# Reordering work across ScalarE, VectorE and GpSimd in the software-pipelined two-layer graph attention loop

A Trainium2 kernel in raw Bass, reviewed for correctness before it was run.

## The reference

~~~python
import numpy as np
import jax
import jax.numpy as jnp
def _softmax(x, axis=-1):
    return jax.nn.softmax(x, axis=axis)
def _gelu(x):
    return jax.nn.gelu(x, approximate=True)
def _silu(x):
    return jax.nn.silu(x)
def _sigmoid(x):
    return jax.nn.sigmoid(x)
def _layernorm(x, axis=-1, eps=1e-5):
    m = jnp.mean(x, axis=axis, keepdims=True)
    v = jnp.var(x, axis=axis, keepdims=True)
    return (x - m) / jnp.sqrt(v + eps)
def _scatter_add(tgt, idx, src, axis=0):
    return tgt.at[idx].add(src)
def _segment_sum(src, seg, n):
    return jax.ops.segment_sum(src, seg, n)
kernel_name = 'mk_adj_seq_d2_adj_512_8e23d1'
def setup_inputs(seed: int = 0):
    np.random.seed(seed)
    _w = jnp.asarray
    def _rec_inputs():
        import jax
        import jax.numpy as jnp
        _gk = jax.random.key(seed)
        x = -0.0005207 + 1.001 * jax.random.normal(jax.random.fold_in(_gk, 1), (128, 128, 512), jnp.float32)
        _w = (1.0 + jnp.arange(128, dtype=jnp.float32)) ** -0.5
        _w = _w / _w.mean()
        _pij = jnp.clip(0.125 * _w[:, None] * _w[None, :], 0.0, 1.0)
        _a = jax.random.uniform(jax.random.fold_in(_gk, 2), (128, 128, 128)) < _pij
        _a = jnp.logical_or(_a, jnp.swapaxes(_a, -1, -2))
        _a = jnp.logical_or(_a, jnp.eye(128, dtype=bool))
        _af = _a.astype(jnp.float32)
        _af = _af * jax.random.uniform(jax.random.fold_in(_gk, 3), (128, 128, 128), jnp.float32, 0.05, 1)
        adj = _af
        return x, adj
    x, adj = _rec_inputs()
    def _L0_gnn_setup():
        import jax, jax.numpy as jnp
        import numpy as np
        NUM_HEADS = 8
        EPS = 1e-09
        key = jax.random.key(seed)
        ks = jax.random.split(key, 8)
        B, N, D = (2, 2048, 512)
        s = 1.0 / np.sqrt(D)
        x = jax.random.normal(ks[0], (B, N, D), dtype=jnp.float32)
        adjacency = jax.random.uniform(ks[1], (B, N, N), dtype=jnp.float32)
        W_q = jax.random.normal(ks[2], (D, D), dtype=jnp.float32) * s
        W_k = jax.random.normal(ks[3], (D, D), dtype=jnp.float32) * s
        W_v = jax.random.normal(ks[4], (D, D), dtype=jnp.float32) * s
        b_q = jnp.zeros((D,), jnp.float32)
        b_k = jnp.zeros((D,), jnp.float32)
        b_v = jnp.zeros((D,), jnp.float32)
        w_g = jax.random.normal(ks[5], (2 * D,), dtype=jnp.float32) * (1.0 / np.sqrt(2 * D))
        b_g = jnp.zeros((), jnp.float32)
        return {'x': x, 'adjacency': adjacency, 'W_q': W_q, 'b_q': b_q, 'W_k': W_k, 'b_k': b_k, 'W_v': W_v, 'b_v': b_v, 'w_g': w_g, 'b_g': b_g}
    _L0_gnn_all = _L0_gnn_setup()
    _L0_gnn_in = {k: v for k, v in _L0_gnn_all.items() if k in ('W_q', 'b_q', 'W_k', 'b_k', 'W_v', 'b_v', 'w_g', 'b_g', )}
    del _L0_gnn_all
    def _L1_gnn_setup():
        import jax, jax.numpy as jnp
        import numpy as np
        import math
        EMBED = 512
        DFF = 512
        B, N = (8, 2048)
        key = jax.random.key(seed)
        ks = jax.random.split(key, 8)
        node_fts = jax.random.normal(ks[0], (B, N, EMBED), dtype=jnp.float32)
        rel_edges = jax.random.randint(ks[1], (B, N, N), 0, 2).astype(jnp.float32)
        s = 1.0 / math.sqrt(EMBED)
        Wq = jax.random.normal(ks[2], (EMBED, DFF), dtype=jnp.float32) * s
        bq = jnp.zeros((DFF,), dtype=jnp.float32)
        Wk = jax.random.normal(ks[3], (EMBED, DFF), dtype=jnp.float32) * s
        bk = jnp.zeros((DFF,), dtype=jnp.float32)
        Wc = jax.random.normal(ks[4], (EMBED, EMBED), dtype=jnp.float32) * s
        gamma = jnp.ones((EMBED,), dtype=jnp.float32)
        beta = jnp.zeros((EMBED,), dtype=jnp.float32)
        return {'node_fts': node_fts, 'rel_edges': rel_edges, 'Wq': Wq, 'bq': bq, 'Wk': Wk, 'bk': bk, 'Wc': Wc, 'gamma': gamma, 'beta': beta}
    _L1_gnn_all = _L1_gnn_setup()
    _L1_gnn_in = {k: v for k, v in _L1_gnn_all.items() if k in ('Wq', 'bq', 'Wk', 'bk', 'Wc', 'gamma', 'beta', )}
    del _L1_gnn_all
    return {
        "x": x,
        "adj": adj,
        "L0_gnn_W_q": _L0_gnn_in["W_q"],
        "L0_gnn_b_q": _L0_gnn_in["b_q"],
        "L0_gnn_W_k": _L0_gnn_in["W_k"],
        "L0_gnn_b_k": _L0_gnn_in["b_k"],
        "L0_gnn_W_v": _L0_gnn_in["W_v"],
        "L0_gnn_b_v": _L0_gnn_in["b_v"],
        "L0_gnn_w_g": _L0_gnn_in["w_g"],
        "L0_gnn_b_g": _L0_gnn_in["b_g"],
        "L1_gnn_Wq": _L1_gnn_in["Wq"],
        "L1_gnn_bq": _L1_gnn_in["bq"],
        "L1_gnn_Wk": _L1_gnn_in["Wk"],
        "L1_gnn_bk": _L1_gnn_in["bk"],
        "L1_gnn_Wc": _L1_gnn_in["Wc"],
        "L1_gnn_gamma": _L1_gnn_in["gamma"],
        "L1_gnn_beta": _L1_gnn_in["beta"],
    }
def reference(x, adj, L0_gnn_W_q, L0_gnn_b_q, L0_gnn_W_k, L0_gnn_b_k, L0_gnn_W_v, L0_gnn_b_v, L0_gnn_w_g, L0_gnn_b_g, L1_gnn_Wq, L1_gnn_bq, L1_gnn_Wk, L1_gnn_bk, L1_gnn_Wc, L1_gnn_gamma, L1_gnn_beta):
    import jax
    import jax.numpy as jnp
    def _L0_gnn_ref(x, adjacency, W_q, b_q, W_k, b_k, W_v, b_v, w_g, b_g):
        import jax, jax.numpy as jnp
        import numpy as np
        NUM_HEADS = 8
        EPS = 1e-09
        B, N, D = x.shape
        H = NUM_HEADS
        hd = D // H
        Q = (x @ W_q + b_q).reshape(B, N, H, hd)
        K = (x @ W_k + b_k).reshape(B, N, H, hd)
        V = (x @ W_v + b_v).reshape(B, N, H, hd)
        scores = jnp.einsum('bihd,bjhd->bhij', Q, K) / jnp.sqrt(jnp.float32(hd))
        a = x @ w_g[:D]
        c = x @ w_g[D:]
        soul_bias = a[:, :, None] + c[:, None, :] + b_g
        scores = scores + (soul_bias + jnp.log(adjacency + EPS))[:, None, :, :]
        attn = jax.nn.softmax(scores, axis=-1)
        out = jnp.einsum('bhij,bjhd->bihd', attn, V).reshape(B, N, D)
        return out + x
    def _L1_gnn_ref(node_fts, rel_edges, Wq, bq, Wk, bk, Wc, gamma, beta):
        import jax, jax.numpy as jnp
        import numpy as np
        import math
        EMBED = 512
        DFF = 512
        B, N = (8, 2048)
        denom = math.sqrt(DFF)
        q = node_fts @ Wq + bq
        k = node_fts @ Wk + bk
        scores = jnp.einsum('bod,bid->boi', q, k) / denom
        mask = rel_edges == 0
        scores = jnp.where(mask, -1e+18, scores)
        attn = jax.nn.softmax(scores, axis=2)
        attn = jnp.where(mask, 0.0, attn)
        ctx = jnp.einsum('boi,bie->boe', attn, node_fts) @ Wc
        x = node_fts + ctx
        mu = jnp.mean(x, axis=-1, keepdims=True)
        var = jnp.mean(jnp.square(x - mu), axis=-1, keepdims=True)
        out = (x - mu) * jax.lax.rsqrt(var + 1e-05) * gamma + beta
        return out
    x = _L0_gnn_ref(x, adj, L0_gnn_W_q, L0_gnn_b_q, L0_gnn_W_k, L0_gnn_b_k, L0_gnn_W_v, L0_gnn_b_v, L0_gnn_w_g, L0_gnn_b_g)
    x = _L1_gnn_ref(x, adj, L1_gnn_Wq, L1_gnn_bq, L1_gnn_Wk, L1_gnn_bk, L1_gnn_Wc, L1_gnn_gamma, L1_gnn_beta)
    return x
_drawn_inputs = setup_inputs
def setup_inputs(seed=0):
    import zlib
    import numpy as np
    out = dict(_drawn_inputs(seed))
    spreads = {'L0_gnn_b_q': (0.0, 0.274),
     'L0_gnn_b_k': (0.0, 0.8),
     'L0_gnn_b_v': (0.0, 0.1),
     'L1_gnn_bq': (0.0, 0.305),
     'L1_gnn_bk': (0.0, 0.8),
     'L1_gnn_gamma': (1.0, 0.2),
     'L1_gnn_beta': (0.0, 0.1)}
    factors = {}
    for name, (base, spread) in spreads.items():
        noise = np.random.default_rng([zlib.crc32(name.encode()), seed]).standard_normal(out[name].shape)
        drawn = base * np.exp(spread * noise) if base else spread * noise
        out[name] = jnp.asarray(drawn.astype(out[name].dtype))
    for name, factor in factors.items():
        out[name] = (out[name] * factor).astype(out[name].dtype)
    return out
~~~

## The kernel before

This version passed the check below.

Parts that the change does not touch are left out, as marked.

~~~python
from collections import namedtuple
from contextlib import ExitStack
import concourse.bass as bass
from concourse import mybir
P = 128
GRAPHS = 128
D = 512
HEADS = 8
HD = D // HEADS
C = D // P
GG = 4
NG = GRAPHS // GG
COLS = GG * P
PAIR = 2 * GG
HALF = PAIR // 2
EPS_ADJ = 1e-9
EPS_LN = 1e-5
MASKED = 1e18
SCALE0 = float(HD) ** -0.5
SCALE1 = float(D) ** -0.5
BIG = 3.0e38
Iteration = namedtuple("Iteration", "t u p par l0 l1 second nxt")
def gnn_program(nc, xT, x, adj, wq, wk, wv, wqT1, wkT1, wc, bq0, bk0, bv0, wg, bg, bq1, bk1,
# ... lines 24 to 27 left out
    ALU = mybir.AluOpType
    ACT = mybir.ActivationFunctionType
    AX = mybir.AxisListType
    adj_v = adj.rearrange("g i j -> i g j")
    with ExitStack() as ctx:
        def sb(name, shape, dt=f32):
            return ctx.enter_context(nc.sbuf_tensor(name, shape, dt))
        def sem(name):
            return ctx.enter_context(nc.semaphore(name))
# ... lines 37 to 88 left out
        bank = [ctx.enter_context(nc.psum_tensor(f"bank{i}", [P, 512], f32)) for i in range(8)]
        PER = dict(pe_q=4, pe_k=4, pe_cb=1, pe_s=8, pe_t=8, pe_v=4, pe_pv=4, pe_g=4, pe_x=4, pe_sa=1,
# ... lines 91 to 135 left out
        def iterations(eng, body):
            def step(p, par, **kinds):
                t = 2 * p + par
                body(Iteration(**{**dict(t=t, u=t - 1, p=p, par=par, l0=True, l1=True, second=False,
                                         nxt=True), **kinds}))
            step(0, 0, l1=False)
            step(0, 1, second=True)
            with eng.Fori(1, NG // 2 - 1) as p:
                step(p, 0)
                step(p, 1)
            step(NG // 2 - 1, 0)
            step(NG // 2 - 1, 1, nxt=False)
            step(NG // 2, 0, l0=False, nxt=False)
        block = ctx.enter_context(nc.Block())
        @block.sync
        def _(sp):
# ... lines 152 to 185 left out
            def body(it):
                t, u = it.t, it.u
                if it.nxt:
                    if it.l1:
                        sp.wait_ge(s["dve_pv"], nth("dve_pv", u, 3))
                    else:
                        sp.wait_ge(s_wlo, 1)
                    load_xT(t + 1, 1 - it.par)
                    for g in range(2):
                        sp.wait_ge(s["dve_a"], nth("dve_a", t, g + 2))
                        load_xn(t + 1, g)
                    if it.l1:
                        sp.wait_ge(s["dve_mask"], nth("dve_mask", u))
                    load_adj(t + 1, 1 - it.par)
# ... lines 200 to 202 left out
                if it.nxt:
                    for g in range(2, 4):
                        sp.wait_ge(s["dve_a"], nth("dve_a", t + 1, g - 2))
                        load_xn(t + 1, g)
                if it.l1:
                    for g in range(GG):
                        store(g)
# ... lines 210 to 213 left out
        def _(pe):
# ... lines 215 to 239 left out
            def project_q(t, c):
                hi_lo(bank[0][:, :], w_cols("q", c), act_cols(x_hi, x_lo)).then_inc(s["pe_q"], 1)
            def v(t, g, first, second):
                if g < 2 and not first and not second:
                    pe.wait_ge(s["dve_res"], nth("dve_res", t - 2, g + 2))
                if g < 2 and second:
                    pe.wait_ge(s["dve_v"], nth("dve_v", t - 1, g + 2))
                if g >= 2:
# ... lines 248 to 282 left out
            def body(it):
                t, u = it.t, it.u
                first, second, last = not it.l1, it.second, not it.l0
                if not last:
                    if first:
# ... lines 288 to 303 left out
                    if first:
                        pe.wait_ge(s_wlo, 7)
                    v(t, 0, first, second)
                if not first:
                    pe.wait_ge(s["dve_pv"], nth("dve_pv", u, 2))
                    pe.wait_ge(s["act_pt"], nth("act_pt", u, 5))
                    turn(u, 3)
                if not last:
                    v(t, 1, first, second)
                if not first:
                    pv(u, 3, 6)
                if not last:
                    scores(t, 0)
                    v(t, 2, first, second)
                    v(t, 3, first, second)
                    project_k(t, 1)
                    project_q(t, 1)
                def gw(c):
                    if c < 2:
# ... lines 323 to 326 left out
                        if c == 0:
                            pe.wait_ge(s["dve_x1"], nth("dve_x1", u, 3))
                            if second:
                                pe.wait_ge(s_wlo, 8)
                    else:
# ... lines 332 to 440 left out
                    pe.wait_ge(s["dve_pv"], nth("dve_pv", t, 0))
                    pe.wait_ge(s["dve_pv"], nth("dve_pv", t, 1))
                    turn(t, 2)
                if not first:
                    cx(3, 3)
                if not last:
                    scores(t, 3)
                    pv(t, 2, 6)
            iterations(pe, body)
        @block.scalar
        def _(act):
            act.wait_ge(s_wld["q"], 16)
            nc.scalar.activation(w_hi["q"][:, :, :], xT_land[1][:, :, :], ACT.Copy, scale=-SCALE0)\
              .then_inc(s_whi, 1)
            act.wait_ge(s_wld["k"], 16)
            nc.scalar.activation(w_hi["k"][:, :, :], v_sb[:, :, :], ACT.Copy).then_inc(s_whi, 1)
            def x_hi_chunk(par, c):
                nc.scalar.activation(x_hi[:, c, :], xT_land[par][:, c, :], ACT.Copy).then_inc(s["act_x"], 1)
            act.wait_ge(s_xT[0], 16)
            for c in range(C):
                x_hi_chunk(0, c)
            act.wait_ge(s_wld["v"], 32)
            for i in range(2):
                op = nc.scalar.activation(w_hi["v"][:, 2 * i:2 * i + 2, :].rearrange("p a b -> p (a b)"),
                                          flat(probsT[i]), ACT.Copy)
            op.then_inc(s_whi, 1)
            for d in range(C):
                act.wait_ge(s_m, d + 1)
                nc.scalar.activation(w_hi["m"][:, d, :], bank[m_banks[d]][:, :], ACT.Copy, scale=-SCALE1)\
                  .then_inc(s_whi, 1)
            act.wait_ge(s_cst, 1)
            act.wait_ge(s_zero, 1)
            def log_adj(t, loads, par):
                act.wait_ge(s_adj[par], 16 * loads)
                nc.scalar.activation(ln_adj[:, :, :], adj_sb[par][:, :, :], ACT.Ln,
                                     bias=eps_c).then_inc(s["act_ln"], 1)
            log_adj(0, 1, 0)
            def k_high(t, c):
                act.wait_ge(s["pe_k"], nth("pe_k", t, c))
                for e in range(2):
                    r = slice(e * HD, (e + 1) * HD)
                    op = nc.scalar.activation(k_hi[r, :, e * P:(e + 1) * P],
                                              bank[1][r, :].rearrange("p (g j) -> p g j", g=GG),
                                              ACT.Identity, bias=bk0_c[r, c:c + 1])
                op.then_inc(s["act_k"], 1)
            def q_high(t, c):
                act.wait_ge(s["pe_q"], nth("pe_q", t, c))
                nc.scalar.activation(q_hi[:, :], bank[0][:, :], ACT.Identity,
                                     bias=nbq0_c[:, c:c + 1]).then_inc(s["act_q"], 1)
            def exps(t, c):
                for h in range(2):
                    act.wait_ge(s["dve_max"], nth("dve_max", t, 2 * c + h))
                    for k in range(h * HALF, (h + 1) * HALF):
                        op = nc.scalar.activation(probs[:, k, :], probs[:, k, :], ACT.Exp,
                                                  bias=nmax[:, k:k + 1], scale=-1.0,
                                                  accum_out=sums[:, k:k + 1])
                    op.then_inc(s["act_exp"], 1)
            def turned(t, c):
                for h in range(2):
                    act.wait_ge(s["pe_t"], nth("pe_t", t, 2 * c + h))
                    nc.scalar.activation(probsT[c % 2][:, h * HALF:(h + 1) * HALF, :]
                                         .rearrange("p a b -> p (a b)"),
                                         bank[6 + h][:, :], ACT.Copy).then_inc(s["act_pt"], 1)
            def x1hi(t, c):
                act.wait_ge(s["dve_pv"], nth("dve_pv", t, c))
                nc.scalar.activation(x1_hi[:, c, :], x1T[:, c, :], ACT.Copy).then_inc(s["act_x1"], 1)
            def body(it):
                t, u = it.t, it.u
                def g_out(c):
                    act.wait_ge(s["pe_g"], nth("pe_g", u, c))
                    nc.scalar.activation(g_sb[c % 2][:, :], bank[2 + c % 2][:, :], ACT.Identity,
                                         bias=u1_c[:, c:c + 1]).then_inc(s["act_g"], 1)
                def x1_out(g):
                    act.wait_ge(s["pe_x"], nth("pe_x", u, g))
                    if not it.second:
                        act.wait_ge(s_out[g], 16 * u)
                    nc.scalar.activation(x1n[:, g, :], bank[1][:, :], ACT.Copy).then_inc(s["act_x1n"], 1)
                def y_out(g):
                    act.wait_ge(s["pe_y"], nth("pe_y", u, g))
                    nc.scalar.activation(y_hi[g % 2][:, :], bank[y_bank(g)][:, :], ACT.Copy)\
                      .then_inc(s["act_y"], 1)
                def norm(g):
                    act.wait_ge(s["pool_nmr"], nth("pool_nmr", u, g))
                    nc.scalar.activation(x1n[:, g, :], x1n[:, g, :], ACT.Identity,
                                         bias=lnst[:, g, 3:4], scale=lnst[:, g, 2:3]).then_inc(s["act_nrm"], 1)
                if it.l0:
                    k_high(t, 0)
                    q_high(t, 0)
                if it.l1:
                    turned(u, 3)
                    x1hi(u, 3)
                if it.l0:
                    exps(t, 0)
                    k_high(t, 1)
                    q_high(t, 1)
                if it.l1:
                    g_out(0)
                    x1_out(0)
                    g_out(1)
                    x1_out(1)
                if it.l0:
                    turned(t, 0)
                if it.l1:
                    g_out(2)
                    x1_out(2)
                    g_out(3)
                    x1_out(3)
                if it.l0:
                    exps(t, 1)
                if it.l1:
                    act.wait_ge(s["dve_max1"], nth("dve_max1", u))
                    for g in range(GG):
                        op = nc.scalar.activation(att1[:, g, :], att1[:, g, :], ACT.Exp,
                                                  bias=nmax1[:, g:g + 1], scale=-1.0,
                                                  accum_out=sums1[:, g:g + 1])
                    op.then_inc(s["act_exp1"], 1)
                    y_out(0)
                    y_out(1)
                if it.l0:
                    k_high(t, 2)
                if it.l1:
                    act.wait_ge(s["pe_tp"], nth("pe_tp", u))
                    nc.scalar.activation(flat(att1T_hi), bank[5][:, :], ACT.Copy).then_inc(s["act_tp"], 1)
                if it.l0:
                    q_high(t, 2)
                    turned(t, 1)
                if it.l1:
                    y_out(2)
                    norm(0)
                    y_out(3)
                    norm(1)
                if not it.l1:
                    act.wait_ge(s_wld["c"], 16)
                    nc.scalar.activation(w_hi["c"][:, :, :], x1T[:, :, :], ACT.Copy).then_inc(s_whi, 1)
                if it.l0:
                    x1hi(t, 0)
                    exps(t, 2)
                    x1hi(t, 1)
                    k_high(t, 3)
                    q_high(t, 3)
                if it.nxt:
                    act.wait_ge(s["pe_q"], nth("pe_q", t, C - 1))
                    act.wait_ge(s_xT[1 - it.par], 16 * (it.p + 1 + it.par))
                    x_hi_chunk(1 - it.par, 0)
                    x_hi_chunk(1 - it.par, 1)
                if it.l0:
                    turned(t, 2)
                if it.nxt:
                    x_hi_chunk(1 - it.par, 2)
                    x_hi_chunk(1 - it.par, 3)
                if it.l0:
                    exps(t, 3)
                    x1hi(t, 2)
                if it.l1:
                    norm(2)
                    norm(3)
                if it.nxt:
                    act.wait_ge(s["dve_b"], nth("dve_b", t))
                    log_adj(t + 1, it.p + 1 + it.par, 1 - it.par)
            iterations(act, body)
        @block.vector
        def _(dve):
            nc.vector.memset(eps_c, EPS_ADJ)
            nc.vector.memset(eps1_c, EPS_LN)
            nc.vector.memset(minus_c, -1.0)
            nc.vector.memset(half_c, -0.5).then_inc(s_half, 1)
            dve.wait_ge(s_whi, 1)
            nc.vector.scalar_tensor_tensor(out=flat(w_lo["q"]), in0=flat(xT_land[1]), scalar=-SCALE0,
                                           in1=flat(w_hi["q"]).bitcast(f32), op0=ALU.mult,
                                           op1=ALU.subtract).then_inc(s_wlo, 1)
            dve.wait_ge(s_whi, 2)
            nc.vector.tensor_tensor(flat(w_lo["k"]), flat(v_sb), flat(w_hi["k"]).bitcast(f32),
                                    ALU.subtract).then_inc(s_wlo, 1)
            def x_low_chunk(t, par, c):
                dve.wait_ge(s["act_x"], nth("act_x", t, c))
                nc.vector.tensor_tensor(x_lo[:, c, :], xT_land[par][:, c, :], x_hi[:, c, :].bitcast(f32),
                                        ALU.subtract).then_inc(s["dve_x"], 1)
            for c in range(C):
                x_low_chunk(0, 0, c)
            dve.wait_ge(s_const, 16 * 8)
            nc.vector.tensor_scalar(nbq0_c, bq0_c, -SCALE0, None, ALU.mult)
            nc.vector.tensor_scalar(nbg_c, bg_c, -1.0, None, ALU.mult)
            dve.wait_ge(s_whi, 3)
            for i in range(2):
                half = slice(2 * i, 2 * i + 2)
                op = nc.vector.tensor_tensor(w_lo["v"][:, half, :].rearrange("p a b -> p (a b)"),
                                             flat(probsT[i]),
                                             w_hi["v"][:, half, :].rearrange("p a b -> p (a b)").bitcast(f32),
                                             ALU.subtract)
            op.then_inc(s_wlo, 1)
            for d in range(C):
                dve.wait_ge(s_whi, 4 + d)
                nc.vector.scalar_tensor_tensor(out=w_lo["m"][:, d, :], in0=bank[m_banks[d]][:, :],
                                               scalar=-SCALE1,
                                               in1=w_hi["m"][:, d, :].bitcast(f32), op0=ALU.mult,
                                               op1=ALU.subtract).then_inc(s_wlo, 1)
            dve.wait_ge(s_m, C + 1)
            nc.vector.tensor_scalar(v1_b[:, :], bank[4][:, :], -SCALE1, None, ALU.mult)
            nc.vector.tensor_scalar(r0_c, bank[5][:, 0:1], -SCALE1, None, ALU.mult)
            nc.vector.tensor_scalar(u1_c, bank[5][:, 1:1 + C], -SCALE1, None, ALU.mult).then_inc(s_cst, 1)
            dve.wait_ge(s_cst, 1)
            dve.wait_ge(s_zero, 1)
            def carry_wait(semaphore, value, word):
                dve.wait_ge(semaphore, value)
                nc.vector.memset(carrier[0:1, word:word + 1], 0.0)
            def k_low(t, c):
                dve.wait_ge(s["act_k"], nth("act_k", t, c))
                for e in range(2):
                    r = slice(e * HD, (e + 1) * HD)
                    op = nc.vector.scalar_tensor_tensor(
                        out=k_lo[r, :, e * P:(e + 1) * P],
                        in0=bank[1][r, :].rearrange("p (g j) -> p g j", g=GG), scalar=bk0_c[r, c:c + 1],
                        in1=k_hi[r, :, e * P:(e + 1) * P].bitcast(f32), op0=ALU.add, op1=ALU.subtract)
                op.then_inc(s["dve_k"], 1)
            def q_low(t, c):
                dve.wait_ge(s["act_q"], nth("act_q", t, c))
                nc.vector.scalar_tensor_tensor(out=q_lo[:, :], in0=bank[0][:, :], scalar=nbq0_c[:, c:c + 1],
                                               in1=q_hi[:, :].bitcast(f32), op0=ALU.add,
                                               op1=ALU.subtract).then_inc(s["dve_q"], 1)
            def v_out(t, g):
                dve.wait_ge(s["pe_v"], nth("pe_v", t, g))
                nc.vector.tensor_tensor(v_sb[:, g, :], bank[2 + g % 2][:, :], bv_b[:, :], ALU.add)\
                  .then_inc(s["dve_v"], 1)
            def bias(t):
                dve.wait_ge(s["pe_cb"], nth("pe_cb", t))
                dve.wait_ge(s["act_ln"], nth("act_ln", t))
                for g in range(GG):
                    op = nc.vector.scalar_tensor_tensor(out=bias0[:, g, :], in0=bank[5][:, g * P:(g + 1) * P],
                                                        scalar=a_c[:, g:g + 1], in1=ln_adj[:, g, :],
                                                        op0=ALU.add, op1=ALU.subtract)
                op.then_inc(s["dve_b"], 1)
            def maxima(t, c):
                for h in range(2):
                    if c == 0 and h == 0:
                        dve.wait_ge(s["dve_b"], nth("dve_b", t))
                    carry_wait(s["pe_s"], nth("pe_s", t, 2 * c + h), 2 * c + h)
                    for k in range(h * HALF, (h + 1) * HALF):
                        op = nc.vector.tensor_tensor_reduce(
                            out=probs[:, k, :], in0=bank[4 + h][:, (k % HALF) * P:(k % HALF + 1) * P],
                            in1=bias0[:, k // 2, :], scale=1.0, scalar=BIG, op0=ALU.add, op1=ALU.min,
                            accum_out=nmax[:, k:k + 1])
                    op.then_inc(s["dve_max"], 1)
            def recips(t, c):
                for h in range(2):
                    dve.wait_ge(s["act_exp"], nth("act_exp", t, 2 * c + h))
                    half = slice(h * HALF, (h + 1) * HALF)
                    nc.vector.reciprocal(rcp[:, half], sums[:, half]).then_inc(s["dve_rcp"], 1)
            def residual0(t, c, b, par):
                dve.wait_ge(s["pe_pv"], nth("pe_pv", t, c))
                nc.vector.tensor_tensor(x1T[:, c, :], bank[b][:, :], xT_land[par][:, c, :], ALU.add)\
                  .then_inc(s["dve_pv"], 1)
            def x1lo(t, c):
                dve.wait_ge(s["act_x1"], nth("act_x1", t, c))
                nc.vector.tensor_tensor(x1_lo[:, c, :], x1T[:, c, :], x1_hi[:, c, :].bitcast(f32),
                                        ALU.subtract).then_inc(s["dve_x1"], 1)
            def gates(t, graphs):
                for g in graphs:
                    dve.wait_ge(s_xn[g % 2], 16 * (2 * t + 1 + g // 2))
                    if g > 0:
                        dve.wait_ge(s["dve_a"], nth("dve_a", t, g - 1))
                    nc.vector.tensor_tensor_reduce(out=scratch[:, :], in0=xn[g % 2][:, :], in1=wg1_b[:, :],
                                                   scale=-1.0, scalar=nbg_c, op0=ALU.mult, op1=ALU.add,
                                                   accum_out=a_c[:, g:g + 1])
                    nc.vector.tensor_tensor_reduce(out=xn[g % 2][:, :], in0=xn[g % 2][:, :], in1=wg2_b[:, :],
                                                   scale=-1.0, scalar=0.0, op0=ALU.mult, op1=ALU.add,
                                                   accum_out=c_c[:, g:g + 1]).then_inc(s["dve_a"], 1)
            gates(0, range(GG))
            def body(it):
                t, u = it.t, it.u
                def row_terms(g):
                    dve.wait_ge(s["act_x1n"], nth("act_x1n", u, g))
                    if g > 0:
                        dve.wait_ge(s["dve_r"], nth("dve_r", u, g - 1))
                    elif it.nxt:
                        dve.wait_ge(s["dve_a"], nth("dve_a", t + 1, 1))
                    else:
                        dve.wait_ge(s["dve_a"], nth("dve_a", NG - 1, 3))
                    nc.vector.tensor_tensor_reduce(out=scratch[:, :], in0=x1n[:, g, :], in1=v1_b[:, :],
                                                   scale=1.0, scalar=r0_c, op0=ALU.mult, op1=ALU.add,
                                                   accum_out=r_c[:, g:g + 1]).then_inc(s["dve_r"], 1)
                def masked_scores():
                    par_u = 1 - it.par
                    dve.wait_ge(s["dve_r"], nth("dve_r", u, 3))
                    nc.vector.tensor_scalar(flat(mask), flat(adj_sb[par_u]), 0.0, None, ALU.not_equal)
                    nc.vector.tensor_scalar(scratch[:, :], flat(adj_sb[par_u]), 0.0, MASKED, ALU.is_equal,
                                            ALU.mult).then_inc(s["dve_mask"], 1)
                    dve.wait_ge(s["dve_mask"], nth("dve_mask", u))
                    dve.wait_ge(s["pe_sa"], nth("pe_sa", u))
                    for g in range(GG):
                        op = nc.vector.scalar_tensor_tensor(out=att1[:, g, :],
                                                            in0=bank[0][:, g * P:(g + 1) * P],
                                                            scalar=r_c[:, g:g + 1], in1=mask[:, g, :],
                                                            op0=ALU.add, op1=ALU.mult)
                    op.then_inc(s["dve_sa"], 1)
                    dve.wait_ge(s["dve_sa"], nth("dve_sa", u))
                    nc.vector.tensor_tensor(flat(att1), flat(att1), scratch[:, :], ALU.add)\
                      .then_inc(s["dve_sub"], 1)
                    dve.wait_ge(s["dve_sub"], nth("dve_sub", u))
                    nc.vector.tensor_reduce(nmax1, att1[:, :, :], AX.X, ALU.min).then_inc(s["dve_max1"], 1)
                def attention1():
                    dve.wait_ge(s["act_exp1"], nth("act_exp1", u))
                    nc.vector.reciprocal(rcp1, sums1).then_inc(s["dve_rcp1"], 1)
                    dve.wait_ge(s["dve_rcp1"], nth("dve_rcp1", u))
                    for g in range(GG):
                        op = nc.vector.scalar_tensor_tensor(out=att1[:, g, :], in0=att1[:, g, :],
                                                            scalar=rcp1[:, g:g + 1], in1=mask[:, g, :],
                                                            op0=ALU.mult, op1=ALU.mult)
                    op.then_inc(s["dve_att1"], 1)
                def att1T_low():
                    dve.wait_ge(s["act_tp"], nth("act_tp", u))
                    nc.vector.tensor_tensor(flat(att1T_lo), bank[5][:, :], flat(att1T_hi).bitcast(f32),
                                            ALU.subtract).then_inc(s["dve_tp"], 1)
                def y_low(g):
                    dve.wait_ge(s["act_y"], nth("act_y", u, g))
                    nc.vector.tensor_tensor(y_lo[g % 2][:, :], bank[y_bank(g)][:, :],
                                            y_hi[g % 2][:, :].bitcast(f32), ALU.subtract)\
                      .then_inc(s["dve_y"], 1)
                def residual1(g, b):
                    dve.wait_ge(s["pe_ctx"], nth("pe_ctx", u, g))
                    nc.vector.tensor_tensor(x1n[:, g, :], bank[b][:, :], x1n[:, g, :], ALU.add)\
                      .then_inc(s["dve_res"], 1)
                    dve.wait_ge(s["dve_res"], nth("dve_res", u, g))
                    nc.vector.bn_stats(bnst[:, :], x1n[:, g, :]).then_inc(s["dve_bn"], 1)
                    carry_wait(s["dve_bn"], nth("dve_bn", u, g), 2 * C + g)
                    nc.vector.bn_aggr(lnst[:, g, 0:2], bnst[:, :]).then_inc(s["dve_mean"], 1)
                if it.l0:
                    k_low(t, 0)
                    q_low(t, 0)
                    bias(t)
                if it.l1:
                    residual0(u, 3, 6, 1 - it.par)
                if it.l0:
                    v_out(t, 0)
                    v_out(t, 1)
                if it.l1:
                    x1lo(u, 3)
                if it.l0:
                    maxima(t, 0)
                    v_out(t, 2)
                    v_out(t, 3)
                    recips(t, 0)
                    k_low(t, 1)
                    q_low(t, 1)
                if it.nxt:
                    dve.wait_ge(s["dve_a"], nth("dve_a", t, 3))
                    gates(t + 1, (0, 1))
                if it.l1:
                    for g in range(GG):
                        row_terms(g)
                if it.l0:
                    maxima(t, 1)
                if it.l1:
                    masked_scores()
                if it.l0:
                    recips(t, 1)
                if it.l1:
                    attention1()
                    y_low(0)
                    y_low(1)
                if it.l0:
                    k_low(t, 2)
                if it.l1:
                    att1T_low()
                if it.l0:
                    q_low(t, 2)
                if it.nxt:
                    gates(t + 1, (2,))
                if it.l1:
                    residual1(0, 2)
                    residual1(1, 3)
                    y_low(2)
                if it.nxt:
                    gates(t + 1, (3,))
                if it.l1:
                    y_low(3)
                if not it.l1:
                    dve.wait_ge(s_whi, 8)
                    nc.vector.tensor_tensor(flat(w_lo["c"]), flat(x1T), flat(w_hi["c"]).bitcast(f32),
                                            ALU.subtract).then_inc(s_wlo, 1)
                    dve.wait_ge(s_wlo, 8)
                if it.l0:
                    residual0(t, 0, 6, it.par)
                    maxima(t, 2)
                    residual0(t, 1, 7, it.par)
                    x1lo(t, 0)
                    x1lo(t, 1)
                    recips(t, 2)
                    k_low(t, 3)
                    q_low(t, 3)
                if it.nxt:
                    for c in range(C):
                        x_low_chunk(t + 1, 1 - it.par, c)
                if it.l0:
                    maxima(t, 3)
                    residual0(t, 2, 6, it.par)
                if it.l1:
                    residual1(2, 2)
                if it.l0:
                    recips(t, 3)
                if it.l1:
                    residual1(3, 3)
                if it.l0:
                    x1lo(t, 2)
            iterations(dve, body)
        @block.gpsimd
        def _(pool):
            nc.gpsimd.memset(k_hi[:, :, :].bitcast(f32), 0.0)
            nc.gpsimd.memset(k_lo[:, :, :].bitcast(f32), 0.0).then_inc(s_zero, 1)
            pool.wait_ge(s_half, 1)
            def probabilities(t, c):
                for h in range(2):
                    half = slice(h * HALF, (h + 1) * HALF)
                    pool.wait_ge(s["dve_rcp"], nth("dve_rcp", t, 2 * c + h))
                    nc.gpsimd.tensor_tensor(probs[:, half, :], probs[:, half, :],
                                            rcp[:, half].unsqueeze(2).to_broadcast([P, HALF, P]), ALU.mult)\
                        .then_inc(s["pool_p"], 1)
            def body(it):
                t, u = it.t, it.u
                def sigma(g):
                    pool.wait_ge(s["dve_mean"], nth("dve_mean", u, g))
                    nc.gpsimd.tensor_tensor(lnst[:, g, 0:1], lnst[:, g, 0:1], minus_c, ALU.mult)
                    nc.gpsimd.tensor_tensor(lnst[:, g, 3:4], lnst[:, g, 1:2], eps1_c, ALU.add)\
                        .then_inc(s["pool_eps"], 1)
                    pool.wait_ge(s["pool_eps"], nth("pool_eps", u, g))
                    nc.gpsimd.tensor_tensor(lnst[:, g, 2:3], lnst[:, g, 3:4], half_c, ALU.pow)\
                        .then_inc(s["pool_rstd"], 1)
                    pool.wait_ge(s["pool_rstd"], nth("pool_rstd", u, g))
                    nc.gpsimd.tensor_tensor(lnst[:, g, 3:4], lnst[:, g, 0:1], lnst[:, g, 2:3], ALU.mult)\
                        .then_inc(s["pool_nmr"], 1)
                def affine(g):
                    pool.wait_ge(s["act_nrm"], nth("act_nrm", u, g))
                    nc.gpsimd.tensor_tensor(x1n[:, g, :], x1n[:, g, :], gamma_b[:, :], ALU.mult)\
                        .then_inc(s["pool_gam"], 1)
                    pool.wait_ge(s["pool_gam"], nth("pool_gam", u, g))
                    nc.gpsimd.tensor_tensor(x1n[:, g, :], x1n[:, g, :], beta_b[:, :], ALU.add)\
                        .then_inc(s["pool_out"], 1)
                if it.l0:
                    probabilities(t, 0)
                    probabilities(t, 1)
                if it.l1:
                    for g in range(2):
                        sigma(g)
                    for g in range(2):
                        affine(g)
                if it.l0:
                    probabilities(t, 2)
                if it.l1:
                    for g in range(2, 4):
                        sigma(g)
                if it.l0:
                    probabilities(t, 3)
                if it.l1:
                    for g in range(2, 4):
                        affine(g)
            iterations(pool, body)
def kernel(x, adj, L0_gnn_W_q, L0_gnn_b_q, L0_gnn_W_k, L0_gnn_b_k, L0_gnn_W_v, L0_gnn_b_v, L0_gnn_w_g,
           L0_gnn_b_g, L1_gnn_Wq, L1_gnn_bq, L1_gnn_Wk, L1_gnn_bk, L1_gnn_Wc, L1_gnn_gamma,
           L1_gnn_beta):
    import numpy as np
    import concourse.bacc as bacc
    from concourse import mybir as mb
    from concourse.bass_utils import run_bass_kernel_spmd
    def host(a):
        return np.asarray(a)
    def chunks(w):
        return host(w).reshape(C, P, -1).transpose(1, 0, 2)
    xs = host(x)
    arrays = {
        "xT": xs.reshape(NG, COLS, C, P).transpose(0, 3, 2, 1).reshape(NG * P, C * COLS),
        "x": xs.reshape(GRAPHS * P, D),
        "adj": host(adj),
        "wq": chunks(L0_gnn_W_q), "wk": chunks(L0_gnn_W_k), "wv": chunks(L0_gnn_W_v),
        "wqT1": chunks(host(L1_gnn_Wq).T), "wkT1": chunks(host(L1_gnn_Wk).T), "wc": chunks(L1_gnn_Wc),
        "bq0": host(L0_gnn_b_q).reshape(C, P).T, "bk0": host(L0_gnn_b_k).reshape(C, P).T,
        "bv0": host(L0_gnn_b_v).reshape(1, D), "wg": host(L0_gnn_w_g).reshape(1, 2 * D),
        "bg": host(L0_gnn_b_g).reshape(1, 1),
        "bq1": host(L1_gnn_bq).reshape(C, P).T, "bk1": host(L1_gnn_bk).reshape(C, P).T,
        "gamma": host(L1_gnn_gamma).reshape(1, D), "beta": host(L1_gnn_beta).reshape(1, D),
        "ident_in": np.eye(P, dtype=np.float32),
    }
    arrays = {n: np.ascontiguousarray(a) for n, a in arrays.items()}
    nc = bacc.Bacc("TRN2", target_bir_lowering=False, num_devices=1, dynamic_dma_scratch_size=1024)
    ins = {n: nc.dram_tensor(f"in_{n}", a.shape, mb.dt.from_np(a.dtype), kind="ExternalInput").ap()
           for n, a in arrays.items()}
    out = nc.dram_tensor("out", (GRAPHS * P, D), mb.dt.float32, kind="ExternalOutput").ap()
    gnn_program(nc, out=out, **ins)
    r = run_bass_kernel_spmd(nc, [{f"in_{n}": a for n, a in arrays.items()}], core_ids=[0])
    return r.results[0]["out"].reshape(GRAPHS, P, D)
~~~

## The change

The change shortens stalls at the seam between two trips of the pipelined loop. ScalarE issues the next logarithm of the adjacency before the late layer-norm work, and the normalisation of the last graph of each group moves into the following trip. VectorE forms the attention bias first and evacuates the first two value projections before the last residual of the previous group, following the order in which TensorE produces them. GpSimd scales the last probabilities before the last graph's sigma, so the transposes that wait on them can start sooner.

~~~diff
--- before.py
+++ after.py
@@ -518,17 +518,19 @@
                 def y_out(g):
                     act.wait_ge(s["pe_y"], nth("pe_y", u, g))
                     nc.scalar.activation(y_hi[g % 2][:, :], bank[y_bank(g)][:, :], ACT.Copy)\
                       .then_inc(s["act_y"], 1)
-                def norm(g):
+                def norm(u, g):
                     act.wait_ge(s["pool_nmr"], nth("pool_nmr", u, g))
                     nc.scalar.activation(x1n[:, g, :], x1n[:, g, :], ACT.Identity,
                                          bias=lnst[:, g, 3:4], scale=lnst[:, g, 2:3]).then_inc(s["act_nrm"], 1)
                 if it.l0:
                     k_high(t, 0)
                     q_high(t, 0)
                 if it.l1:
                     turned(u, 3)
+                    if not it.second:
+                        norm(u - 1, 3)
                     x1hi(u, 3)
                 if it.l0:
                     exps(t, 0)
                     k_high(t, 1)
@@ -565,11 +567,11 @@
                     q_high(t, 2)
                     turned(t, 1)
                 if it.l1:
                     y_out(2)
-                    norm(0)
+                    norm(u, 0)
                     y_out(3)
-                    norm(1)
+                    norm(u, 1)
                 if not it.l1:
                     act.wait_ge(s_wld["c"], 16)
                     nc.scalar.activation(w_hi["c"][:, :, :], x1T[:, :, :], ACT.Copy).then_inc(s_whi, 1)
                 if it.l0:
@@ -590,14 +592,15 @@
                     x_hi_chunk(1 - it.par, 3)
                 if it.l0:
                     exps(t, 3)
                     x1hi(t, 2)
-                if it.l1:
-                    norm(2)
-                    norm(3)
                 if it.nxt:
                     act.wait_ge(s["dve_b"], nth("dve_b", t))
                     log_adj(t + 1, it.p + 1 + it.par, 1 - it.par)
+                if it.l1:
+                    norm(u, 2)
+                    if not it.l0:
+                        norm(u, 3)
             iterations(act, body)
         @block.vector
         def _(dve):
             nc.vector.memset(eps_c, EPS_ADJ)
@@ -763,17 +766,15 @@
                     nc.vector.bn_stats(bnst[:, :], x1n[:, g, :]).then_inc(s["dve_bn"], 1)
                     carry_wait(s["dve_bn"], nth("dve_bn", u, g), 2 * C + g)
                     nc.vector.bn_aggr(lnst[:, g, 0:2], bnst[:, :]).then_inc(s["dve_mean"], 1)
                 if it.l0:
+                    bias(t)
                     k_low(t, 0)
                     q_low(t, 0)
-                    bias(t)
-                if it.l1:
-                    residual0(u, 3, 6, 1 - it.par)
-                if it.l0:
                     v_out(t, 0)
                     v_out(t, 1)
                 if it.l1:
+                    residual0(u, 3, 6, 1 - it.par)
                     x1lo(u, 3)
                 if it.l0:
                     maxima(t, 0)
                     v_out(t, 2)
@@ -884,13 +885,13 @@
                         affine(g)
                 if it.l0:
                     probabilities(t, 2)
                 if it.l1:
-                    for g in range(2, 4):
-                        sigma(g)
+                    sigma(2)
                 if it.l0:
                     probabilities(t, 3)
                 if it.l1:
+                    sigma(3)
                     for g in range(2, 4):
                         affine(g)
             iterations(pool, body)
 def kernel(x, adj, L0_gnn_W_q, L0_gnn_b_q, L0_gnn_W_k, L0_gnn_b_k, L0_gnn_W_v, L0_gnn_b_v, L0_gnn_w_g,
~~~

## The check

The check is the build for the chip, then a run in the instruction-level simulator with its race detector on. The run must end, and the outputs must be finite and agree with the reference within bounds. The ways it can end:

A. it passes
B. a data race: two accesses to the same memory (SBUF, PSUM or DRAM) that nothing orders, a PSUM bank conflict among them
C. a semaphore race: a wait that different increments can meet, or an increment or clear that is not ordered with a wait and can change what the wait sees
D. deadlock or hang: instructions wait on each other for ever, whether the build finds the cycle, the simulator stops, or the run times out
E. NaN or inf turns up in an output or on the way
F. wrong values: finite, but they differ from the reference by more than the check allows
G. a read of memory that was never written or still holds another tile's data, or an access out of bounds
H. the build refuses the kernel: no space, an operand or instruction that the hardware rules do not allow, or a check of the builder such as low-precision accumulation
I. the chip stops the program with an error

## The review, before the run

Notation: trip `t` runs layer 0 of group t and layer 1 of group u = t−1.

**1. `v_sb` across the VectorE reorder (least trusted).** `v_out(t, g)` writes `v_sb[:, g, :]`. The index has no parity, so `v_sb` is a single buffer of four graphs. It is V for the `pv` matmuls, and no other copy of V is made in the visible code.

TensorE's order at the top of a trip is visible: `v(t, 0, ...)`, `turn(u, 3)`, `v(t, 1, ...)`, then `pv(u, 3, 6)`. The last value product of the old group therefore still reads the old V after both new projections have been issued.

Before the change, VectorE ran `residual0(u, 3, 6, ...)` first. Its `dve.wait_ge(s["pe_pv"], nth("pe_pv", t, c))`, with t=u and c=3, meant that `pv(u, 3)` had finished before `v_out(t, 0)` touched `v_sb`. That wait did two jobs: it guarded bank 6, and it guarded the overwrite of `v_sb`.

After the change VectorE runs `bias(t)`, `k_low`, `q_low`, `v_out(t, 0)`, `v_out(t, 1)`, and only then `residual0(u, 3)`. Its waits before the first write are `pe_cb(t)`, `act_ln(t)`, `act_k(t,0)`, `act_q(t,0)` and `pe_v(t,0)`. The `pe_v` waits are met by matmuls that precede `pv(u, 3)` on TensorE. The `pe_cb` and ScalarE waits do not show `pv(u, 3)` complete either.

Take t=1, u=0. `v_out(1, 0)` needs `pe_v` = 5 and `v_out(1, 1)` needs 6. At count 6, `pv(0, 3)` has only been issued or is still running. VectorE replaces `v_sb[:, 0, :]` and `v_sb[:, 1, :]`, including the columns of heads 6 and 7, while TensorE reads them for group 0. Nothing orders the write after the read. The skill page "Trainium Architecture — The Big Picture" says that the engines run in parallel and synchronise only through semaphores. The same pair recurs on every later trip with both layers.

`v_out(t, 2)` and `v_out(t, 3)` remain safe, since they follow `residual0(u, 3)`.

**2. `bias` ahead of `k_low`/`q_low`.** A TensorE wait on `dve_b` alone no longer implies `dve_k` and `dve_q`. The body of `scores` is left out. If it waits on `dve_q` for every chunk, it is safe. A cycle would need `pe_cb(t)` or `act_ln(t)` to wait on `dve_k(t,0)` or `dve_q(t,0)`, and neither the broadcast of `c_c` nor the logarithm of the adjacency has a use for those. `bias0` is still guarded by the `dve_b` wait in `maxima`.

**3. Deferred `norm(u-1, 3)`.** Trip 1 skips it through `if not it.second`. Trips 2 to 32 cover groups 0 to 30, and trip 32 adds `norm(u, 3)` for group 31, giving 32 in all. The order on `act_nrm` stays (u,0), (u,1), (u,2), (u,3), so the counts still match `affine`.

**4. `x1n[:, 3, :]`.** `norm(u-1, 3)` precedes `x1_out(3)` on ScalarE. That copy waits `s_out[g], 16 * u`, behind `affine(3)` and the store of group u−1. Safe.

**5. `lnst`.** GpSimd's next `sigma(3)` follows `affine(3)`, which waits on `act_nrm`. VectorE's next `bn_aggr` is behind `x1_out(3)`. Safe.

**6. Cycles.** GpSimd's trip t−1 ends in `affine(3)`, which now needs ScalarE's trip t up to `turned(u, 3)`. That needs `probabilities(u, 3)`, already issued earlier on GpSimd, plus `dve_pv(u,2)` from the previous VectorE trip. The SP queue has loaded xT, xn and adj for t before it blocks in the store. No loop found.

**7. `log_adj` before `norm(u, 2)`.** It still waits on `dve_b(t)` and the load count; `norm(u, 2)` needs `sigma(2)`, ahead of `probabilities(t, 3)`. Safe.

**8. `residual0(u, 3)` later.** The bank 6 read still precedes `maxima(t, 0)`, from which the probabilities for the next `turn` follow. The xT reload still waits on `dve_pv(u,3)`. Safe.

Shapes, dtypes and numerics are unchanged. Without a race detector, the stale-V overwrite could surface as wrong values in channels 384–511 of layer 0.

Chances: A 5%, B 84%, C 2%, D 4%, E 1%, F 3%, G 0%, H 1%, I 0%.

Forecast: B.

## The result

The version failed with a data race.

~~~text
RaceCondition: Single-core race (core 0)
READ(v_sb) without proper synchronization with prior op WRITE(v_sb) which is DVE instruction #172, but this READ is only synchronized with DVE instructions through #163.
Prior Instruction I-4549 : DVE TensorTensor wait:S[pe_v]>=5 out=[dt.float32@v_sb_set:[[2048, 128], [1, 512]]] in=[dt.float32@bank2_set:[[512, 128], [1, 512]], dt.float32@bv_b_set:[[512, 128], [1, 512]]] op=AluOpType.add  update:S[dve_v]++1
Current Instruction I-764 :  PE Matmult wait:S[act_pt]>=7 out=[dt.float32@bank6_set:[[512, 64], [1, 128]]] in=[dt.float32@probsT1_set:[[1024, 128], [1, 128]], dt.float32@v_sb_set+384:[[2048, 128], [1, 64]]] start_tensor_calc=True stop_tensor_calc=True tile_size=(128, 64) tile_position=(0, 0) 
~~~

## The repair

A later version passed the same check. Against the failing version:

~~~diff
--- before.py
+++ after.py
@@ -764,22 +764,26 @@
                       .then_inc(s["dve_res"], 1)
                     dve.wait_ge(s["dve_res"], nth("dve_res", u, g))
                     nc.vector.bn_stats(bnst[:, :], x1n[:, g, :]).then_inc(s["dve_bn"], 1)
                     carry_wait(s["dve_bn"], nth("dve_bn", u, g), 2 * C + g)
                     nc.vector.bn_aggr(lnst[:, g, 0:2], bnst[:, :]).then_inc(s["dve_mean"], 1)
                 if it.l0:
                     bias(t)
                     k_low(t, 0)
                     q_low(t, 0)
+                    if it.l1:
+                        dve.wait_ge(s["pe_pv"], nth("pe_pv", u, 3))
                     v_out(t, 0)
+                if it.l1:
+                    residual0(u, 3, 6, 1 - it.par)
+                if it.l0:
                     v_out(t, 1)
                 if it.l1:
-                    residual0(u, 3, 6, 1 - it.par)
                     x1lo(u, 3)
                 if it.l0:
                     maxima(t, 0)
                     v_out(t, 2)
                     v_out(t, 3)
                     recips(t, 0)
                     k_low(t, 1)
                     q_low(t, 1)
                 if it.nxt:
~~~

## Why

`v_sb` holds V for the four graphs of one group. Its index has no parity, so the next group overwrites it in place. TensorE's visible order at the top of a trip is `v(t, 0, first, second)`, `turn(u, 3)`, `v(t, 1, first, second)`, then `pv(u, 3, 6)`. The last value product of the old group u = t−1 therefore still reads the old V after two projections of the new group have been issued.

Before the change, VectorE ran `residual0(u, 3, 6, 1 - it.par)` ahead of `v_out(t, 0)`. Its first line, `dve.wait_ge(s["pe_pv"], nth("pe_pv", t, c))`, called with t=u and c=3, served two purposes. It made the bank 6 result ready for the residual, and it held back the overwrite of `v_sb` until `pv(u, 3)` was done. The change moved `residual0(u, 3)` behind `v_out(t, 0)` and `v_out(t, 1)`, and the second purpose was lost.

The tool's message fits this at the first trip with both layers, t=1 and u=0.

- **The write.** I-4549 waits `pe_v>=5`. With four increments per group, 5 is the first of group 1, so this is `v_out(1, 0)`. It reads `bank2`, adds `bv_b` and writes `v_sb` from offset 0, all 512 columns of graph 0.
- **The read.** I-764 waits `act_pt>=7`. `turned` makes two increments for each of four chunks, eight per group, so 7 is the first half of chunk 3 of group 0. The operand `probsT1` is `probsT[c % 2]` for c=3. `v_sb+384` with 64 columns is graph 0, head 6. This is a matmul of `pv(0, 3, 6)`.

The count `pe_v` = 5 is reached before `turn(0, 3)`. The read must still wait for that turn and for ScalarE's copy of it. The message calls the write the prior operation, so in this run the new V of graph 0 arrived before this matmul had read the old one.

VectorE issues seven instructions for `bias`, `k_low` and `q_low` between the end of trip 0 and this write. Counting back from #172, the limit #163 falls before the first of them, if each single wait rides on its instruction as it does in the message. TensorE's knowledge of VectorE thus stopped near the end of trip 0. Which instruction #163 is exactly is not settled.

The repair's new lines, `if it.l1:` and `dve.wait_ge(s["pe_pv"], nth("pe_pv", u, 3))` before `v_out(t, 0)`, remove the fault. At t=1 the wait is for `pe_pv` = 4, the same count `residual0` uses to read the finished bank. It comes before both early writes, so it covers graphs 0 and 1. The first trip has no old group and skips it. This is a true ordering of the write after the reads, so it cures the fault and does not merely quiet the checker.

The repair also moves `residual0(u, 3)` between `v_out(t, 0)` and `v_out(t, 1)`. By then its own wait is already met, so for `v_sb` the move adds nothing. The new wait without the move was not run, nor was the move without the wait; the move alone would leave `v_out(t, 0)` unguarded.

The early `bias`, the deferred `norm(u - 1, 3)`, the earlier `log_adj` and the split `sigma` calls all remain in the version that passed, so they did not cause this failure.

The evidence does not show the output values of the failing version. The report names graph 0 only; the same hazard on graph 1 and on later trips follows from the code and was not reported.

## On a chip

Yes, depending on timing: TensorE could multiply the old group's probabilities by the new group's V for graphs 0 and 1, giving finite but wrong layer-0 values in channels 384–511, with no error raised by the code. This rests on the order in the code and on the skill page "Trainium Architecture — The Big Picture", which says the engines run in parallel and synchronise only through semaphores; it was not run on a chip.

## The review in hindsight

The review named the fault, the buffer, the trip and the letter. The deciding step was to ask what else the moved wait had been ordering: "That wait did two jobs: it guarded bank 6, and it guarded the overwrite of `v_sb`." It then listed the waits left in front of `v_out(t, 0)` and set them against TensorE's visible order, with `pe_v` counts 5 and 6 worked out for t=1. The tool's `pe_v>=5` and `v_sb_set+384` match that count and its "columns of heads 6 and 7".

One statement is too narrow. It rightly allows that `pv(0, 3)` "has only been issued or is still running", but then has the write fall "while TensorE reads them for group 0". The reading matmul also waits on `act_pt`, which needs `turn(0, 3)` and ScalarE's `turned`, so it need not have begun. The report shows the write already ahead of the read, so the old V could be gone entirely rather than changed during the read.

The other moves it called safe stayed in place in the version that passed, except that `residual0(u, 3)` went back up ahead of `v_out(t, 1)`.

## What to carry to other kernels

When an instruction that carries a semaphore wait is moved later on its engine, list every later instruction that the wait was holding back, not only the operand it was written for. For each buffer that they overwrite, first of all one without a parity index, find its last reader on each other engine in that engine's own order, and check that some wait before the next write implies that reader's completion. If the move is wanted, consider leaving the wait where it was and moving only the work, and then check again what the work's own later reads, writes and increment no longer order.
